# A change to a kernel

A Trainium2 kernel in raw Bass. Each change is traced through the code before it is run; then its result is given, and at the end why.

## The inputs

From the reference program:

~~~python
kernel_name = 'mk_macaron_d1_jaxref_r4_e2ba7e'
~~~

The reference program's inputs, by name, type and shape:

~~~text
L0_attn_x: float32 [8, 512, 256]
L0_attn_Wq: float32 [256, 512]
L0_attn_Wk: float32 [256, 512]
L0_attn_Wv: float32 [256, 512]
L0_attn_betas: float32 [1, 8, 1, 64]
L0_attn_Wo: float32 [512, 256]
L0_ffn_q_w: float32 [256, 256]
L0_ffn_q_b: float32 [256]
L0_ffn_k_w: float32 [256, 128]
L0_ffn_k_b: float32 [128]
L0_ffn_v_w: float32 [256, 128]
L0_ffn_v_b: float32 [128]
L0_ffn_o_w: float32 [256, 256]
L0_ffn_o_b: float32 [256]
L0_ffn_router_w: float32 [256, 8]
L0_ffn_router_b: float32 [8]
L0_ffn_w1: float32 [8, 256, 512]
L0_ffn_b1: float32 [8, 512]
L0_ffn_w2: float32 [8, 512, 256]
L0_ffn_b2: float32 [8, 256]
~~~

## The kernel

This version passes the check below. Parts that the changes do not touch are left out, as marked.

~~~python
from contextlib import ExitStack
import numpy as np
import concourse.bass as bass
from concourse import mybir
from concourse.bass import ds
ALU = mybir.AluOpType
ACT = mybir.ActivationFunctionType
F32 = mybir.dt.float32
BF16 = mybir.dt.bfloat16
I32 = mybir.dt.int32
AX = mybir.AxisListType
P = 128
EPS = 1e-5
def wait(eng, sem, value):
    if not (isinstance(value, int) and value <= 0):
        eng.wait_ge(sem, value)
class Steps:
    def __init__(self, eng, sem, unit, per_unit):
        self.eng, self.sem, self.base, self.per_unit, self.n = eng, sem, unit * per_unit, per_unit, 0
    def own(self, instruction):
        instruction.then_inc(self.sem, 1)
        self.n += 1
        self.eng.wait_ge(self.sem, self.base + self.n)
    def end(self):
        assert self.n == self.per_unit, (self.n, self.per_unit)
LN_STEPS = 6
# ... lines 27 to 37 left out
def ln_refine(dve, s, ve, sd, rs, part):
    if part == 0:
        s.own(dve.tensor_tensor(sd[:, :], rs[:, :], rs[:, :], ALU.mult))
        s.own(dve.tensor_tensor(sd[:, :], sd[:, :], ve[:, :], ALU.mult))
    else:
        s.own(dve.tensor_scalar(sd[:, :], sd[:, :], -0.5, 1.5, ALU.mult, ALU.add))
        s.own(dve.tensor_tensor(rs[:, :], rs[:, :], sd[:, :], ALU.mult))
def ln_scale(dve, X, HS, mv, rs, t):
    return dve.tensor_scalar(HS[:, t, :], X[:, t, :], mv[:, t, 0:1], rs[:, t:t + 1], ALU.subtract, ALU.mult)
def region_rows(tokens):
    return tokens + P
def attend_and_route(nc, new_sem, tag, nth, x_in, xr_out, xs, bank, ident, tri, w, scratch, routing, dims,
                     fold):
    B, S, D, H, HD, KPH, E, F = dims
    T, DC, FC = S // P, D // P, F // P
    QUARTERS, HALVES = 4, 2
    HQ = H // QUARTERS
    PARTS = 3
    TERMS = [(0, 0), (1, 0), (2, 0), (0, 1), (1, 1), (0, 2)]
    K_MAX = 96
    K_EXP = K_MAX + PARTS
    PV_W = 32
    SC = H * T
# ... lines 61 to 81 stand in the diff
        def sem(name):
            return new_sem(f"ffn_{name}")
        X, HS, XR = sb("x", [P, T, D]), sb("hs", [P, T, D]), sb("xr", [P, T, D])
        stats = sb("stats", [P, T, 6])
        mv = sb("mv", [P, T, 2])
        ve, lg, sd, rs = sb("ve", [P, T]), sb("lg", [P, T]), sb("sd", [P, T]), sb("rs", [P, T])
        carrier = sb("carrier", [P, 1])
        hsT = sb("hsT", [P, DC, S])
        qf, kf = sb("qf", [P, S]), sb("kf", [P, S])
        qres, kres = sb("qres", [P, S]), sb("kres", [P, S])
        q3, k3 = sb("q3", [P, PARTS, S], BF16), sb("k3", [P, PARTS, S], BF16)
        QS = [sb(f"QS{i}", [K_EXP, H, S], BF16) for i in range(2)]
        KS = [sb(f"KS{i}", [K_EXP, H, S], BF16) for i in range(2)]
        V = [sb(f"V{i}", [P, T, H, PV_W]) for i in range(2)]
        M = sb("M", [P, T, H])
        mres = sb("mres", [P, T, HH])
        m3 = sb("m3", [P, T, PARTS, HH], BF16)
        mT = sb("mT", [PARTS * HH, S], BF16)
        PT = sb("PT", [P, 8, S])
        PVS = sb("PVS", [P, HALVES, S])
        rec = sb("rec", [P, T, H])
        AO = [sb(f"AO{i}", [P, T, H * KPH]) for i in range(2)]
        aoT = sb("aoT", [P, S])
# ... lines 105 to 116 left out
        zero, half = sb("zero", [P, 1]), sb("half", [P, T])
        pool_carrier = sb("pool_carrier", [P, 1])
        x_loaded, xr_ready, xr_stored = sem("x_loaded"), sem("xr_ready"), sem("xr_stored")
        var_ready, log_ready, rs_ready, hs_ready = sem("var_ready"), sem("log_ready"), sem("rs_ready"), sem("hs_ready")
        hsT_filled, hsT_ready = sem("hsT_filled"), sem("hsT_ready")
        q_filled, k_filled, v_filled = sem("q_filled"), sem("k_filled"), sem("v_filled")
        q_ready, k_ready, v_ready = sem("q_ready"), sem("k_ready"), sem("v_ready")
# ... lines 124 to 130 stand in the diff
        pvT_filled, ao_ready = sem("pvT_filled"), sem("ao_ready")
        aoT_filled, aoT_ready = sem("aoT_filled"), sem("aoT_ready")
        router_filled, logits_ready, ex_ready = sem("router_filled"), sem("logits_ready"), sem("ex_ready")
        chosen_ready, prefix_filled, rows_ready, rows_stored = (
            sem("chosen_ready"), sem("prefix_filled"), sem("rows_ready"), sem("rows_stored"))
        pads_ready, pads_stored = sem("pads_ready"), sem("pads_stored")
        dve_front, dve_scm, dve_post, pool_front = sem("dve_front"), sem("dve_scm"), sem("dve_post"), sem("pool_front")
# ... lines 138 to 146 left out
        SCE, SIDE, PVB, SCM = bank[0:2], bank[2:4], bank[4], bank[5:8]
        def run_turns(eng, turn, after_first=None, after_second=None, after_third=None):
            turn(None, None, START, None)
            if after_first is not None and fold is not None:
                after_first()
            turn(None, START, START + 1, None)
            if after_second is not None and fold is not None:
                after_second()
# ... lines 155 to 166 stand in the diff
            if par is not None:
                return (par + offset) % 2
            return unit % 2 if unit is not None else None
        block = ctx.enter_context(nc.Block())
        @block.sync
        def _(sp):
            def load(a):
                sp.dma_start(X[:, :, :], x_in[a - START].rearrange("(t p) d -> p t d", p=P)).then_inc(x_loaded, 16)
            def stack_half(a, half, par, free):
# ... lines 176 to 179 left out
                heads = slice(half * H // 2, (half + 1) * H // 2)
                for n, (i, j) in enumerate(TERMS):
                    at = slice(n * KPH, (n + 1) * KPH)
                    for to, source in ((QS[par], q_scr[i]), (KS[par], k_scr[j])):
# ... lines 184 to 196 stand in the diff
                    wait(sp, half_loaded[1], f * HALF)
                    if not isinstance(f, int) or f + 1 < END:
                        load(f + 1)
                    sp.wait_ge(q3_ready, f + 1)
                    sp.dma_start(q_scr.rearrange("c r t -> r c t"), q3[:, :, :]).then_inc(split_stored, 16)
                    sp.wait_ge(k3_ready, f + 1)
                    sp.dma_start(k_scr.rearrange("c r t -> r c t"), k3[:, :, :]).then_inc(split_stored, 16)
                if s is not None:
                    maxima(s, 0, par_s)
                if f is not None:
# ... lines 207 to 214 stand in the diff
            if fold is not None:
                fold["load"](sp)
            run_turns(sp, turn)
            sp.wait_ge(xr_stored, 16 * END)
            sp.wait_ge(m_stored, 16 * HALVES * END)
            sp.wait_ge(split_stored, 32 * END)
            sp.wait_ge(rows_stored, ROWS * END)
            sp.wait_ge(pads_stored, 16 * E * (nth + 1))
        @block.gpsimd
        def _(pool):
# ... lines 225 to 227 left out
            def prepare_stacks(i, done):
                pool.memset(QS[i][0:K_MAX, :, :], 0.0).then_inc(init, 1)
                pool.memset(KS[i][0:K_MAX, :, :], 0.0).then_inc(init, 1)
                pool.wait_ge(init, INIT - N_INIT + done + 2)
                pool.memset(KS[i][K_MAX:K_EXP, :, :], 1.0).then_inc(init, 1)
# ... lines 233 to 240 left out
            nothing = zero[:, :].to_broadcast([P, S])
            def residual(a):
                pool.wait_ge(hs_ready, a + 1)
                wait(pool, xr_stored, a * 16)
                pool.tensor_tensor(XR[:, :, :], HS[:, :, :], half[:, :].unsqueeze(2).to_broadcast([P, T, D]),
                                   ALU.mult).then_inc(xr_half, 1)
                pool.wait_ge(xr_half, a + 1)
                pool.tensor_tensor(XR[:, :, :], XR[:, :, :], X[:, :, :], ALU.add).then_inc(xr_ready, 1)
            def split(a):
                s = Steps(pool, pool_front, a, 6)
                wait(pool, split_stored, a * 32)
                for whole, rest, parts, ready, done in ((qf, qres, q3, q_ready, q3_ready), (kf, kres, k3, k_ready, k3_ready)):
                    pool.wait_ge(ready, a + 1)
                    s.own(pool.tensor_tensor(parts[:, 0, :], whole[:, :], nothing, ALU.add))
                    s.own(pool.tensor_tensor(rest[:, :], whole[:, :], parts[:, 0, :], ALU.subtract))
                    s.own(pool.tensor_tensor(parts[:, 1, :], rest[:, :], nothing, ALU.add))
                    pool.tensor_tensor(parts[:, 2, :], rest[:, :], parts[:, 1, :], ALU.subtract).then_inc(done, 1)
                s.end()
            def send_rows(a, par):
                pool.wait_ge(ao_ready, (a + 1) * 2)
# ... lines 261 to 271 left out
            def turn(e, s, f, p, par=None):
                if f is not None:
                    residual(f)
                    split(f)
                if p is not None:
                    send_rows(p, parity(p, 1, par))
                if s is None and p is None:
                    prepare_stacks(1, 6)
# ... lines 280 to 285 left out
            run_turns(pool, turn, after_second=complete_biases)
# ... lines 287 to 292 left out
        def _(act):
            def root(a):
                ln_root(act, ve, lg, rs, var_ready, log_ready, rs_ready, a)
            def evacuate_hsT(a):
                for c in range(DC):
                    act.wait_ge(hsT_filled, a * DC + c + 1)
                    act.activation(hsT[:, c, :], SIDE[c], ACT.Copy).then_inc(hsT_ready, 1)
            def evacuate_qk(a):
                wait(act, q3_ready, a)
                act.wait_ge(q_filled, a + 1)
                act.activation(qf[:, :], SIDE[0][:, :], ACT.Identity, bias=w["q_bs"][:, 0:1],
# ... lines 304 to 306 left out
                act.activation(kf[:, :], SIDE[1][:, :], ACT.Identity, bias=w["k_b"][:, 0:1]).then_inc(k_ready, 1)
            def evacuate_aoT(a):
                act.wait_ge(aoT_filled, a + 1)
                act.activation(aoT[:, :], SIDE[0][:, :], ACT.Copy).then_inc(aoT_ready, 1)
            def router_exp(a):
                act.wait_ge(logits_ready, a + 1)
                act.activation(L[:, :, :], L[:, :, :], ACT.Exp).then_inc(ex_ready, 1)
            def pv_out(a, half):
                if half == 0:
                    wait(act, pvT_filled, a * 2)
                act.wait_ge(pv_used, a * SC + (half + 1) * PER_HALF)
# ... lines 318 to 320 left out
            def turn(e, s, f, p, par=None):
                for g in range(GROUPS):
                    if e is not None:
                        for i in range(g * HQ, (g + 1) * HQ):
                            act.wait_ge(sce_filled, e * SC + i + 1)
                            wait(act, pv_used, e * SC + i - 7)
                            act.activation(PT[:, i % 8, :], SCE[i % 2][:, :], ACT.Exp).then_inc(probs_ready, 1)
                    if f is not None and g in FRONT:
                        FRONT[g](f)
                    if p is not None and g in POST:
                        POST[g](p)
                    if e is not None and g == HH:
                        pv_out(e, 0)
                if e is not None:
                    pv_out(e, 1)
# ... lines 336 to 344 left out
            run_turns(act, turn, after_first=evacuate_folds)
        @block.vector
        def _(dve):
            def evacuate_v(a, par, n):
                if n == 0:
                    wait(dve, pv_used, (a - 1) * SC)
                    dve.wait_ge(v_filled, a + 1)
                to = V[par][:, :, :, :].rearrange("p t (g two) c -> p t g two c", two=2)
                source = SIDE[1].rearrange("p (t g two k) -> p t g two k", t=T, two=2, k=KPH)
                bias = w["v_b"][:, :].rearrange("p (g two k) -> p g two k", two=2, k=KPH)
                last = dve.tensor_tensor(to[:, :, :, n, n * PV_S:n * PV_S + KPH], source[:, :, :, n, :],
                                         bias[:, :, n, :].unsqueeze(1).to_broadcast([P, T, HH, KPH]), ALU.add)
                if n == 1:
                    last.then_inc(v_ready, 1)
            def statistics(a, s, n):
                if n == 0:
                    dve.wait_ge(x_loaded, a * 16 + 16)
                one = dve.bn_stats(stats[:, n, :], X[:, n, :])
# ... lines 363 to 372 left out
                if n >= 2:
                    ln_refine(dve, s, ve, sd, rs, n - 2)
            def normalise(a, s, n):
                one = ln_scale(dve, X, HS, mv, rs, n)
# ... lines 377 to 398 stand in the diff
                        return
                    dve.wait_ge(pvT_filled, a * 2 + n + 1)
                    out = SIDE[n].rearrange("p (t h c) -> p t h c", t=2, c=PV_S)
                    ts = slice(2 * n, 2 * n + 2)
                    s.own(dve.reciprocal(rec[:, ts, :], out[:, :, :, KPH]))
                    dve.tensor_tensor(AO[par][:, ts, :].rearrange("p t (h k) -> p t h k", k=KPH), out[:, :, :, 0:KPH],
                                      rec[:, ts, :].unsqueeze(3).to_broadcast([P, 2, H, KPH]),
                                      ALU.mult).then_inc(ao_ready, 1)
                return piece
            per_token = small[:, :].unsqueeze(2).to_broadcast([P, T, E])
            def logits(a, s, n, par):
                if n < HQ - 1:
                    return
                dve.wait_ge(router_filled, a + 1)
                s.own(dve.tensor_tensor(L[:, :, :], SIDE[1][:, 0:T * E].rearrange("p (t e) -> p t e", e=E),
                                        w["logit_b"][:, :].unsqueeze(1).to_broadcast([P, T, E]), ALU.add))
                s.own(dve.tensor_reduce(small[:, :], L[:, :, :], AX.X, ALU.max))
                dve.tensor_tensor(L[:, :, :], L[:, :, :], per_token, ALU.subtract).then_inc(logits_ready, 1)
            other = pr[:, :, :].unsqueeze(2).to_broadcast([P, T, E, E])
            this = pr[:, :, :].unsqueeze(3).to_broadcast([P, T, E, E])
            def compare_experts(a, s, n, par):
                if n == 0:
                    dve.wait_ge(ex_ready, a + 1)
                    s.own(dve.tensor_reduce(small[:, :], L[:, :, :], AX.X, ALU.add))
                if n == 1:
                    s.own(dve.reciprocal(small[:, :], small[:, :]))
                    s.own(dve.tensor_tensor(pr[:, :, :], L[:, :, :], per_token, ALU.mult))
# ... lines 426 to 429 left out
            def rank_experts(a, s, n, par):
                if n == 0:
                    s.own(dve.tensor_tensor(eq[:, :, :, :], eq[:, :, :, :],
                                            tri[:, :, :].unsqueeze(1).to_broadcast([P, T, E, E]), ALU.mult))
                if n == 1:
                    s.own(dve.tensor_tensor(gt[:, :, :, :], gt[:, :, :, :], eq[:, :, :, :], ALU.add))
                if n == 2:
                    s.own(dve.tensor_reduce(rank[:, :, :], gt[:, :, :, :], AX.X, ALU.add))
# ... lines 438 to 441 left out
            def weigh_experts(a, s, n, par):
                if n == 0:
                    s.own(dve.scalar_tensor_tensor(comb[:, :, :], rank[:, :, :], 1.5, pr[:, :, :], ALU.is_lt, ALU.mult))
                    s.own(dve.tensor_reduce(small[:, :], comb[:, :, :], AX.X, ALU.add))
# ... lines 446 to 448 left out
                if n == 2:
                    s.own(dve.tensor_tensor(comb[:, :, :], comb[:, :, :], per_token, ALU.mult))
                if n < HQ - 1:
                    return
                s.own(dve.tensor_tensor(picked[:, :, :, :], hot[:, :, :, :],
                                        comb[:, :, :].unsqueeze(2).to_broadcast([P, T, 2, E]), ALU.mult))
                s.own(dve.tensor_reduce(weights[:, :, :], picked[:, :, :, :], AX.X, ALU.add))
                s.own(dve.tensor_scalar(CW[:, ds((a - START) * T, T), :], weights[:, :, :], OUT_SCALE, None, ALU.mult))
            def place(a, s, n, par):
                if n == 0:
                    dve.wait_ge(prefix_filled, a + 1)
                    prefix = SIDE[0][:, 0:T * E].rearrange("p (t e) -> p t e", e=E)
                    s.own(dve.tensor_tensor(row[:, :, :], prefix,
                                            start_row[:, :].unsqueeze(1).to_broadcast([P, T, E]), ALU.add))
                    s.own(dve.tensor_tensor(start_row[:, :], start_row[:, :], SIDE[0][:, T * E:(T + 1) * E], ALU.add))
# ... lines 464 to 466 left out
                s.own(dve.tensor_tensor(picked[:, :, :, :], hot[:, :, :, :],
                                        row[:, :, :].unsqueeze(2).to_broadcast([P, T, 2, E]), ALU.mult))
                s.own(dve.tensor_reduce(rows_f[:, :, :], picked[:, :, :, :], AX.X, ALU.add))
                s.own(dve.tensor_scalar(ROW[:, ds((a - START) * T, T), :], rows_f[:, :, :], 0.0, None, ALU.add))
                dve.tensor_copy(rows_i[:, :, :], rows_f[:, :, :]).then_inc(rows_ready, 1)
            FRONT = {0: statistics, 1: deviation, 2: refine, 3: normalise}
# ... lines 473 to 479 stand in the diff
                    for i in range(g * HQ, (g + 1) * HQ):
                        if s is not None:
                            maximum(s, i)
                        if s is not None and i < 2:
                            evacuate_v(s, parity(s, 1, par), i)
                        if f is not None and g in FRONT:
# ... lines 486 to 499 stand in the diff
            for i in range(2):
                last = dve.memset(V[i][:, :, :, :], 0.0)
            dve.memset(chosen[:, T, :], 0.0)
            s.own(last)
# ... lines 504 to 511 left out
            run_turns(dve, turn, after_third=await_biases)
            s.own(dve.tensor_tensor(pad_f[:, :], start_row[:, :], w["partition"][:, 0:1].to_broadcast([P, E]), ALU.add))
            dve.tensor_copy(pad_i[:, :], pad_f[:, :]).then_inc(pads_ready, 1)
            s.end()
        @block.tensor
        def _(pe):
            def turn_hs(a, n):
                c, first = n // 2, n % 2 * 2
# ... lines 520 to 525 stand in the diff
                    last.then_inc(hsT_filled, 1)
            def project_qk(a, n):
                if n == 0:
                    pe.wait_ge(hsT_ready, (a + 1) * DC)
                filled, weight = ((q_filled, w["q_w"]), (k_filled, w["k_w"]))[n // 2]
                c = n % 2
                last = pe.matmul(SIDE[n // 2][:, :], weight[:, c, :], hsT[:, c, :], start=(c == 0), stop=(c == DC - 1))
                if c == DC - 1:
                    last.then_inc(filled, 1)
            def release_front(a, n):
                if n == 0:
# ... lines 537 to 542 stand in the diff
                if t == T - 1:
                    last.then_inc(v_filled, 1)
            def turn_pv(a, t, par):
                if t == 0:
                    pe.wait_ge(pvs_ready, (a + 1) * HALVES)
                if t == 2:
                    pe.wait_ge(v_ready, min(a + 3, END) if isinstance(a, int) else a + 3)
                for half in range(HALVES):
                    at = (t % 2 * HALVES + half) * P
                    last = pe.transpose(SIDE[t // 2][:, at:at + P], PVS[:, half, t * P:(t + 1) * P], ident[:, :])
                if t % 2:
                    last.then_inc(pvT_filled, 1)
            def turn_ao(a, t, par):
                if t == 0:
                    pe.wait_ge(ao_ready, (a + 1) * 2)
                last = pe.transpose(SIDE[0][:, t * P:(t + 1) * P], AO[par][:, t, :], ident[:, :])
# ... lines 559 to 563 left out
            def router(a, t, par):
                last = pe.matmul(SIDE[1][:, t * E:(t + 1) * E], aoT[:, t * P:(t + 1) * P], w["logit_w"][:, :],
# ... lines 566 to 568 left out
            def prefix(a, n, par):
                if n == 0:
                    pe.wait_ge(chosen_ready, a + 1)
                    pe.matmul(SIDE[0][:, 0:(T + 1) * E], w["before_b"][:, :], chosen[:, :, :].rearrange("p t e -> p (t e)"),
                              start=True, stop=False)
                last = pe.matmul(SIDE[0][:, (n + 1) * E:(T + 1) * E].rearrange("p (t e) -> p t e", e=E), w["ones_b"][:, :],
# ... lines 575 to 577 left out
            def release_post(a, n, par):
                if n == 0:
                    pe.wait_ge(logits_ready, a + 1)
                    pe.wait_ge(rows_ready, a + 1)
            FRONT = {5: turn_hs, 6: project_qk, 7: release_front, 15: project_v}
# ... lines 583 to 600 stand in the diff
                last.then_inc(mT_filled, 1)
            def score(a, i, par):
                q, j = divmod(i, PER_Q)
                t, h = j // HQ, head(q, j % HQ)
                if i % PER_HALF == 0:
                    pe.wait_ge(m_loaded[i // PER_HALF], a * 16 + 16)
                wait(pe, probs_ready, a * SC + i - 1)
                pe.matmul(SCE[i % 2][:, :], KS[par][0:K_EXP, h, t * P:(t + 1) * P], QS[par][0:K_EXP, h, :],
                          start=True, stop=True).then_inc(sce_filled, 1)
            def weigh(a, i, par):
                q, j = divmod(i, PER_Q)
                t, hq = j // HQ, j % HQ
                if i % PER_HALF == 0:
                    wait(pe, pvs_ready, a * HALVES + i // PER_HALF)
                pe.wait_ge(probs_ready, a * SC + i + 1)
                pe.matmul(PVB[hq * PV_W:(hq + 1) * PV_W, :], V[par][:, t, head(q, hq), :], PT[:, i % 8, :],
                          start=(t == 0 and q % 2 == 0), stop=(t == T - 1 and q % 2 == 1)).then_inc(pv_used, 1)
            def turn(e, s, f, p, par=None):
                par_e, par_s = parity(e, 0, par), parity(s, 1, par)
                if e is not None:
                    pe.wait_ge(v_ready, e + 1)
                for g in range(GROUPS):
                    for i in range(g * HQ, (g + 1) * HQ):
                        if e is not None:
                            score(e, i, par_e)
                        if s is not None:
                            score_for_max(s, i, par_s)
                        if p is not None and g in POST:
# ... lines 629 to 635 stand in the diff
                            weigh(e, i, par_e)
# ... lines 637 to 644 stand in the diff
                last.then_inc(owT_filled, 1)
                pe.wait_ge(owT_ready, 1)
                pe.wait_ge(wide_ready, 1)
                for at, left in ((0, fold["owT"]), (E, fold["o_b_wide"])):
# ... lines 649 to 667 left out
            run_turns(pe, turn, after_first=fold_weights, after_second=release_folds)
def tile_tables(nc, new_sem, tag, nth, w, tri, routing, tokens, E, NT, load):
# ... lines 670 to 673 left out
    with ExitStack() as ctx:
# ... lines 675 to 689 left out
        def _(dve):
            s = Steps(dve, step, nth, 21)
            own = s.own
            j = w["tile"][:, :]
            own(dve.tensor_tensor(count[:, :], start_row[:, :], w["region"][:, :], ALU.subtract))
            own(dve.tensor_tensor(above[:, :, :], count[:, :].unsqueeze(2).to_broadcast([P, E, RUNGS]),
                                  w["rung"][:, :].unsqueeze(1).to_broadcast([P, E, RUNGS]), ALU.is_gt))
            own(dve.tensor_reduce(tiles[:, :], above[:, :, :], AX.X, ALU.add))
            own(dve.tensor_tensor(low[:, :, :], tri[:, :, :], tiles[:, :].unsqueeze(1).to_broadcast([P, E, E]), ALU.mult))
            own(dve.tensor_reduce(ends[:, :], low[:, :, :], AX.X, ALU.add))
# ... lines 700 to 704 left out
            own(dve.tensor_reduce(expert[:, :], past[:, :, :], AX.X, ALU.add))
            own(dve.tensor_tensor(work[:, :, :], past[:, :, :],
                                  tiles[:, :].unsqueeze(1).to_broadcast([P, NT, E]), ALU.mult))
            own(dve.tensor_reduce(first[:, :], work[:, :, :], AX.X, ALU.add))
            own(dve.tensor_tensor(first[:, :], jj[:, :], first[:, :], ALU.subtract))
            own(dve.tensor_scalar(at[:, :], expert[:, :], float(REG), None, ALU.mult))
            own(dve.scalar_tensor_tensor(at[:, :], first[:, :], float(P), at[:, :], ALU.mult, ALU.add))
            dve.tensor_copy(tables[:, 0, :], expert[:, :])
            own(dve.tensor_copy(tables[:, 1, :], at[:, :]))
            own(dve.tensor_scalar(tiles[:, :], tiles[:, :], -float(P), float(REG), ALU.mult, ALU.add))
            own(dve.tensor_tensor(unused[:, :, :], ROW[:, :, :].rearrange("p t n -> p (t n)").unsqueeze(2).to_broadcast([P, PAIRS, E - 1]),
                                  w["region"][:, 1:E].unsqueeze(1).to_broadcast([P, PAIRS, E - 1]), ALU.is_ge))
            own(dve.tensor_tensor(unused[:, :, :], unused[:, :, :],
                                  tiles[:, 0:E - 1].unsqueeze(1).to_broadcast([P, PAIRS, E - 1]), ALU.mult))
            own(dve.tensor_reduce(less[:, :], unused[:, :, :], AX.X, ALU.add))
            own(dve.tensor_tensor(IDX[:, :, :].rearrange("p t n -> p (t n)"), ROW[:, :, :].rearrange("p t n -> p (t n)"),
                                  less[:, :], ALU.subtract))
            s.end()
def experts(nc, new_sem, tag, nth, xs, ys, bank, ident, w, loaded, load_rest, routing, dims, NT):
    B, S, D, H, HD, KPH, E, F = dims
# ... lines 725 to 729 left out
    with ExitStack() as ctx:
        def sb(name, shape, dt=F32):
            return ctx.enter_context(nc.sbuf_tensor(f"{tag}_{name}", shape, dt))
        def sem(name):
            return new_sem(f"moe_{name}")
# ... lines 735 to 737 left out
        Y = sb("y", [P, 2, D])
# ... lines 739 to 744 left out
        XB, HB, OB = bank[0:2], bank[2:4], bank[6:8]
        def run_slots(eng, slot):
# ... lines 747 to 750 left out
            with eng.Fori(0, n) as k:
                for odd in range(2):
                    slot(peeled + odd, k)
            for s in range(peeled + 2 * n, NT + STAGES - 1):
                slot(s, 0)
        def live(s, k, stage):
            return 0 <= s - stage < NT or not isinstance(k, int)
# ... lines 758 to 851 left out
def combine(nc, new_sem, tag, nth, xr, ys, x_out, routing, dims):
    B, S, D = dims[0:3]
    T = S // P
    BASE = nth * B
    GATHERED = 2 * T * 16
    IDX, CW = routing["IDX"], routing["CW"]
    with ExitStack() as ctx:
        def sb(name, shape, dt=F32):
            return ctx.enter_context(nc.sbuf_tensor(f"{tag}_{name}", shape, dt))
        def sem(name):
            return new_sem(f"combine_{name}")
        XR = [sb(f"xr{i}", [P, T, D]) for i in range(2)]
        R = [sb(f"rows{i}", [P, T, 2, D]) for i in range(2)]
        Y = [sb(f"y{i}", [P, T, D]) for i in range(2)]
# ... lines 866 to 876 left out
        def _(sp):
# ... lines 878 to 887 left out
            with sp.Fori(0, B // 2 - 1) as k:
# ... lines 889 to 891 left out
            for i in range(2):
                store(B // 2 - 1, i)
            for i in range(2):
                sp.wait_ge(y_stored[i], 16 * ((BASE + B) // 2 + 1))
        @block.gpsimd
        def _(pool):
# ... lines 898 to 903 left out
            with pool.Fori(0, B // 2) as k:
# ... lines 905 to 915 left out
        def _(dve):
# ... lines 917 to 920 left out
            def add(k, i):
# ... lines 922 to 926 left out
                for n in range(2):
                    for t in range(T):
                        last = dve.scalar_tensor_tensor(Y[i][:, t, :], R[i][:, t, n, :], cw[i][:, t, n:n + 1],
                                                        Y[i][:, t, :] if n else XR[i][:, t, :], ALU.mult, ALU.add)
# ... lines 931 to 935 left out
            with dve.Fori(0, B // 2 - 1) as k:
# ... lines 937 to 941 left out
            for i in range(2):
                add(B // 2 - 1, i)
def attention_pass(nc, new_sem, tag, xr, ys, x_mid, x_out, bank, ident, ident_b, w, load, routing,
                   B, S, D, H, DK, LSEG):
    T, DC, NSEG, PAIRS = S // P, D // P, S // LSEG, H // 2
# ... lines 947 to 953 left out
    FRONT, PER_TILE = LN_STEPS + 1, 6
# ... lines 955 to 962 left out
    assert len(PLACES) == 2 * SLOTS and len(ORDER) == sum(COUNT.values())
    with ExitStack() as ctx:
        def sb(name, shape, dt=F32):
            return ctx.enter_context(nc.sbuf_tensor(f"{tag}_{name}", shape, dt))
        def sem(name):
            return new_sem(f"{tag}_{name}")
        R = sb("rows", [P, T, 2, D])
        idx, cw = sb("idx", [P, T, 2], I32), sb("cw", [P, T, 2])
        zero, pool_carrier = sb("zero", [P, 1]), sb("pool_carrier", [P, 1])
        X, XR, HS, Y = sb("x", [P, T, D]), sb("xr", [P, T, D]), sb("hs", [P, T, D]), sb("y", [P, T, D])
# ... lines 973 to 975 left out
        hsT = sb("hsT", [P, DC, S])
        qk = [sb(f"qk{i}", [P, QK, S]) for i in range(2)]
        sqk = [sb(f"sqk{i}", [P, QK, S]) for i in range(2)]
        low = sb("low", [P, 2, S])
# ... lines 980 to 1006 left out
        SC, AMB, LB, OB, RING = bank[0:2], bank[2:4], bank[4], bank[5], bank[6:8]
        def ring(kind, i):
            return ORDER.index((kind, i)) % 2
        def run_turns(eng, turn):
            turn(None, 0, 1)
            turn(0, 1, 0)
            with eng.Fori(0, (B - 4) // 2) as k:
                for odd in range(2):
                    b = k * 2 + (1 + odd)
                    turn(b, b + 1, (1 + odd) % 2)
            for b in range(1 + (B - 4) // 2 * 2, B):
                turn(b, b + 1 if b + 1 < B else None, b % 2)
        def has_beyond(n):
            return n is not None and (not isinstance(n, int) or n + 1 < B)
        block = ctx.enter_context(nc.Block())
        @block.sync
        def _(sp):
            def load_x(a):
                sp.dma_start(X[:, :, :], xr[a].rearrange("(t p) d -> p t d", p=P)).then_inc(x_loaded, 16)
            def turn(b, n, par):
                if b is not None:
                    wait(sp, y_ready, b * T)
                    sp.dma_start(XR[:, :, :], x_mid[b].rearrange("(t p) d -> p t d", p=P)).then_inc(xr_loaded, 16)
                if n is not None:
                    sp.wait_ge(mid_ready, n + 1)
                    sp.dma_start(x_mid[n].rearrange("(t p) d -> p t d", p=P), X[:, :, :]).then_inc(mid_stored, 16)
                    sp.wait_ge(mid_stored, n * 16 + 16)
                if has_beyond(n):
                    wait(sp, hs_ready, n + 1)
                    load_x(n + 1)
                if b is not None:
                    wait(sp, y_ready, b * T + T)
                    sp.dma_start(x_out[b].rearrange("(t p) d -> p t d", p=P), Y[:, :, :]).then_inc(y_stored, 16)
            load_x(0)
            load(sp, la_loaded)
            run_turns(sp, turn)
            sp.wait_ge(y_stored, 16 * B)
        @block.gpsimd
        def _(pool):
# ... lines 1046 to 1063 left out
            def turn(b, n, par):
                if has_beyond(n):
                    gather(n + 1)
            pool.wait_ge(init, INIT)
            gather(0)
            run_turns(pool, turn)
        @block.scalar
        def _(act):
# ... lines 1072 to 1098 left out
            def turn(b, n, par):
                for slot in range(SLOTS):
                    if b is not None and slot < T:
                        act.wait_ge(s_ready, b * T + slot + 1)
                        act.activation(SS[:, slot % 2, :, :], SS[:, slot % 2, :, :], ACT.Exp,
                                       scale=SCALE).then_inc(e_ready, 1)
                    if n is not None:
                        evacuate(*PLACES[2 * slot][0], n, 1 - par)
                    if b is not None and slot >= 2:
                        g = b * T + (slot - 2)
                        act.wait_ge(attT_filled, g + 1)
                        wait(act, o_filled, g)
                        act.activation(attT[:, :, :].rearrange("p c i -> p (c i)"), OB, ACT.Copy).then_inc(attT_ready, 1)
                    if n is not None:
                        prepare(2 * slot, n, 1 - par)
                    if b is not None and 1 <= slot <= T:
                        g = b * T + (slot - 1)
                        for half in range(2):
                            act.wait_ge(pbT_filled, g * 2 + half + 1)
                            if half == 0:
                                wait(act, l_filled, g)
                            act.activation(PBT[:, half * PAIRS:(half + 1) * PAIRS, :].rearrange("p h i -> p (h i)"),
                                           (LB, OB)[half], ACT.Copy).then_inc(pbT_ready, 1)
                    if n is not None:
                        prepare(2 * slot + 1, n, 1 - par)
                    if has_beyond(n) and slot == T:
                        root(n + 1)
# ... lines 1126 to 1130 left out
            run_turns(act, turn)
        @block.vector
        def _(dve):
# ... lines 1134 to 1137 left out
            def combine_rows(a, s):
# ... lines 1139 to 1141 left out
                for n in range(2):
                    for t in range(T):
                        last = dve.scalar_tensor_tensor(X[:, t, :], R[:, t, n, :], cw[:, t, n:n + 1], X[:, t, :],
                                                        ALU.mult, ALU.add)
# ... lines 1146 to 1149 left out
                if not isinstance(a, int) or a + 1 < B:
                    call_for_rows(a + 1)
            def variance(a, s):
                for t in range(T):
                    last = dve.bn_stats(stats[:, t, :], X[:, t, :])
# ... lines 1155 to 1157 left out
            def normalise(a, s):
# ... lines 1159 to 1162 left out
                for t in range(T):
                    last = ln_scale(dve, X, HS, mv, rs, t)
                last.then_inc(hs_ready, 1)
                s.end()
            def subtract_maximum(t, g, s):
                dve.wait_ge(s_filled, g + 1)
                for n in range(2):
                    sc = SC[n][:, 0:PAIRS * LSEG].rearrange("p (h j) -> p h j", j=LSEG)
                    last = dve.tensor_reduce(mx[:, n * PAIRS:(n + 1) * PAIRS], sc, AX.X, ALU.max)
                s.own(last)
                for n in range(2):
                    sc = SC[n][:, 0:PAIRS * LSEG].rearrange("p (h j) -> p h j", j=LSEG)
                    last = dve.tensor_tensor(SS[:, t % 2, n * PAIRS:(n + 1) * PAIRS, :], sc,
                                             mx[:, n * PAIRS:(n + 1) * PAIRS].unsqueeze(2).to_broadcast([P, PAIRS, LSEG]),
                                             ALU.subtract)
# ... lines 1178 to 1184 left out
            def probabilities(t, g, s):
                dve.wait_ge(e_ready, g + 1)
                s.own(dve.tensor_reduce(rr[:, :], SS[:, t % 2, :, :], AX.X, ALU.add))
                s.own(dve.reciprocal(rr[:, :], rr[:, :]))
                wait(dve, pbT_filled, (g - 1) * 2)
                for n in range(2):
                    half = slice(n * LSEG, (n + 1) * LSEG)
                    last = dve.tensor_tensor(PB[t % 2][half, :, half], SS[half, t % 2, :, :],
                                             rr[half, :].unsqueeze(2).to_broadcast([LSEG, H, LSEG]), ALU.mult)
                last.then_inc(pb_ready, 1)
            def from_memory(t, g, s):
# ... lines 1196 to 1201 left out
                for n in range(2):
                    am = AMB[n][:, 0:PAIRS * VW].rearrange("p (c v) -> p c v", v=VW)
                    last = dve.tensor_tensor(by_head[:, n, :, :], am[:, :, 0:DK],
                                             rz[:, n, :].unsqueeze(2).to_broadcast([P, PAIRS, DK]), ALU.mult)
# ... lines 1206 to 1231 left out
            def turn(b, n, par):
                s = Steps(dve, dve_tile, b, PER_TILE * T) if b is not None else None
                beyond = Steps(dve, dve_front, n + 1, FRONT) if has_beyond(n) else None
                for slot in range(SLOTS):
                    tile = b is not None and slot < T
                    if tile:
                        subtract_maximum(slot, b * T + slot, s)
                    if tile:
                        from_memory(slot, b * T + slot, s)
                        probabilities(slot, b * T + slot, s)
                    if n is not None:
                        prepare(2 * slot, n, 1 - par)
                    if b is not None and slot >= 2:
                        put_out(slot - 2, b, b * T + (slot - 2))
                    if n is not None:
                        prepare(2 * slot + 1, n, 1 - par)
                    if b is not None and 1 <= slot <= T:
                        add_up(slot - 1, b * T + (slot - 1), s)
                    if has_beyond(n) and slot >= T - 1:
                        (combine_rows, variance, normalise)[slot - (T - 1)](n + 1, beyond)
                for steps in (s, beyond):
                    if steps is not None:
                        steps.end()
# ... lines 1255 to 1261 left out
            dve.tensor_scalar(w["omg"][:, :], w["gate"][:, :], -1.0, 1.0, ALU.mult, ALU.add).then_inc(gate_step, 1)
# ... lines 1263 to 1268 left out
        def _(pe):
# ... lines 1270 to 1326 left out
            def item(kind, i, n, par):
# ... lines 1328 to 1351 left out
                if kind == "mem":
# ... lines 1353 to 1356 left out
                    t, rows = i // 2, slice((i % 2) * LSEG, (i % 2 + 1) * LSEG)
# ... lines 1358 to 1362 left out
            def turn(b, n, par):
                if b is not None:
                    pe.wait_ge(drained["mem"], (b + 1) * U)
                for slot in range(SLOTS):
                    if b is not None and slot < T:
                        score(slot, b * T + slot, par)
                        recall(slot, b * T + slot, par)
                    places = PLACES[2 * slot] if n is not None else []
                    for kind, i in places[:1]:
                        item(kind, i, n, 1 - par)
                    if b is not None and slot >= 2:
                        turn_out(b * T + (slot - 2))
                    for kind, i in places[1:]:
                        item(kind, i, n, 1 - par)
                    if b is not None and slot >= 2:
                        project_out(b * T + (slot - 2))
                    if b is not None and 1 <= slot <= T:
                        turn_probabilities(slot - 1, b * T + (slot - 1))
                    for kind, i in PLACES[2 * slot + 1] if n is not None else []:
                        item(kind, i, n, 1 - par)
                    if b is not None and 1 <= slot <= T:
                        weigh(slot - 1, b * T + (slot - 1), par)
# ... lines 1385 to 1387 left out
def macaron(nc, x, Wq, Wk, Wv, betas, Wo, q_w, q_b, k_w, k_b, v_w, v_b, o_w, o_b,
            router_w, router_b, w1, b1, w2, b2, out):
    B, S, D = x.shape
    E, _, F = w1.shape
    H = 16
    LAT = k_w.shape[1]
    KPH, HD = LAT // H, D // H
    AH, ADK = betas.shape[1], betas.shape[3]
    LSEG = 64
# ... lines 1397 to 1401 left out
    with ExitStack() as ctx:
# ... lines 1403 to 1405 left out
        def sem(name):
            if name not in semaphores:
                semaphores[name] = ctx.enter_context(nc.semaphore(name))
            return semaphores[name]
        bank = [ctx.enter_context(nc.psum_tensor(f"bank{i}", [P, 512], F32))[:, :] for i in range(8)]
# ... lines 1411 to 1425 left out
        xr = nc.dram_tensor("xr", (B, S, D), F32, kind="Internal").ap()
# ... lines 1427 to 1435 left out
        def load_and_make():
            with ExitStack() as inner:
# ... lines 1438 to 1480 left out
                def _(dve):
# ... lines 1482 to 1492 left out
                    dve.tensor_scalar(w["q_bs"][:, :], w["q_bs"][:, :], 1.0 / float(np.sqrt(KPH)), None,
                                      ALU.mult).then_inc(made, 1)
# ... lines 1495 to 1536 left out
        with ExitStack() as inner:
# ... lines 1538 to 1547 left out
            attention_pass(nc, sem, "la", xr, ys, x1, x2, bank, ident, w["ident_b"], la, load_la, routing, B, S, D, AH, ADK, LSEG)
# ... lines 1549 to 1569 left out
~~~

## The check

Each version is built for the chip and then run in the instruction-level simulator with its race detector on. The run must end, and the outputs must be finite and agree with the reference within bounds. A version can fail by a data race, a semaphore race, a deadlock, NaN or inf, wrong values, a read of memory that it has not written, or a refusal by the build. The simulator fills memory that was never written with NaN and refuses most reads of bytes that still belong to an earlier tile.

## Change 1, to the kernel above

~~~diff
--- before.py
+++ after.py
@@ -61,21 +61,17 @@
     PER_Q, PER_HALF, HH = SC // QUARTERS, SC // HALVES, H // HALVES
     PV_S = PV_W // 2
     GROUPS = SC // HQ
+    G_LAST, G_FIRST = 0, 12
     SCORE_SCALE = 1.0 / float(np.sqrt(KPH))
     OUT_SCALE = 0.5 * 0.3
     START, END = nth * B, (nth + 1) * B
-    A_FRONT, A_SCM, A_POST = LN_STEPS, 3 * HALVES, 2 + 22
-    PER_UNIT = SC + HALVES
+    A_FRONT, A_SCM, A_POST = LN_STEPS, 3, 2 + 22
     ROWS = 2 * T * 16
     HALF = 2 * len(TERMS) * 16
     q_scr, k_scr, m_scr = scratch
     ROW, CW, start_row = routing["ROW"], routing["CW"], routing["start_row"]
     def head(q, g):
         return q // 2 * HH + g * 2 + q % 2
-    def max_slot(half):
-        return (half + 1) * PER_HALF + min(HQ, SC - (half + 1) * PER_HALF) + half
-    def score_slot(i):
-        return i + sum(1 for half in range(HALVES) if i >= (half + 1) * PER_HALF + HQ)
     with ExitStack() as ctx:
         def sb(name, shape, dt=F32):
             return ctx.enter_context(nc.sbuf_tensor(f"{tag}_{name}", shape, dt))
@@ -124,7 +120,7 @@
         q3_ready, k3_ready = sem("q3_ready"), sem("k3_ready")
         split_stored, half_loaded = sem("split_stored"), [sem(f"half_loaded{i}") for i in range(2)]
         scm_filled, scm_drained = sem("scm_filled"), sem("scm_drained")
-        m3_ready, mT_filled = sem("m3_ready"), sem("mT_filled")
+        m3_ready, mT_filled, mT_ready = sem("m3_ready"), sem("mT_filled"), sem("mT_ready")
         m_stored, m_loaded = sem("m_stored"), [sem(f"m_loaded{half}") for half in range(HALVES)]
         sce_filled, probs_ready = sem("sce_filled"), sem("probs_ready")
         pv_used, pvs_ready = sem("pv_used"), sem("pvs_ready")
@@ -155,12 +151,7 @@
             turn(START, START + 1, START + 2, None)
             if after_third is not None and fold is not None:
                 after_third()
-            full = B - 3
-            with eng.Fori(0, full // 2) as k:
-                for odd in range(2):
-                    b = k * 2 + (START + 1 + odd)
-                    turn(b, b + 1, b + 2, b - 1, (START + 1 + odd) % 2)
-            for b in range(START + 1 + full // 2 * 2, END + 1):
+            for b in range(START + 1, END + 1):
                 turn(b if b < END else None, b + 1 if b + 1 < END else None,
                      b + 2 if b + 2 < END else None, b - 1)
         def parity(unit, offset, par):
@@ -184,13 +175,15 @@
                         sp.dma_start(to[at, heads, :], source.rearrange("(h k) t -> k h t", k=KPH)[:, heads, :]) \
                           .then_inc(half_loaded[half], 16)
             def maxima(a, half, par):
-                sp.wait_ge(scm_drained, a * PER_UNIT + max_slot(half) + 1)
+                sp.wait_ge(mT_ready, a * HALVES + half + 1)
                 sp.dma_start(m_scr[half], mT[:, :]).then_inc(m_stored, 16)
                 sp.wait_ge(m_stored, (a * HALVES + half) * 16 + 16)
                 sp.dma_start(QS[par][K_MAX:K_EXP, half * HH:(half + 1) * HH, :],
                              m_scr[half].rearrange("(c h) t -> c h t", h=HH)).then_inc(m_loaded[half], 16)
             def turn(e, s, f, p, par=None):
-                par_s, par_f = parity(s, 1, par), parity(f, 0, par)
+                par_e, par_s, par_f = parity(e, 0, par), parity(s, 1, par), parity(f, 0, par)
+                if e is not None:
+                    maxima(e, 1, par_e)
                 if f is not None:
                     sp.wait_ge(xr_ready, f + 1)
                     sp.dma_start(xr_out[f - START].rearrange("(t p) d -> p t d", p=P), XR[:, :, :]).then_inc(xr_stored, 16)
@@ -207,8 +200,6 @@
                     if e is None:
                         sp.wait_ge(init, INIT if s is not None else INIT - 3)
                     stack_half(f, 0, par_f, e * SC + SC // 2 if e is not None else None)
-                if s is not None:
-                    maxima(s, 1, par_s)
                 if f is not None:
                     stack_half(f, 1, par_f, (e + 1) * SC if e is not None else None)
             load(START)
@@ -377,22 +368,25 @@
                 if n == T - 1:
                     one.then_inc(hs_ready, 1)
             def maximum(a, i):
-                n = score_slot(i)
                 dve.wait_ge(scm_filled, a * SC + i + 1)
                 h, t = i // T, i % T
-                dve.tensor_reduce(M[:, t, h:h + 1], SCM[n % 3][:, :], AX.X, ALU.max).then_inc(scm_drained, 1)
-            def split_maxima(a, half, s):
+                dve.tensor_reduce(M[:, t, h:h + 1], SCM[(a * SC + i) % 3][:, :], AX.X, ALU.max).then_inc(scm_drained, 1)
+            def split_maxima(a, half, s, n):
                 mh = M[:, :, half * HH:(half + 1) * HH]
-                dve.wait_ge(scm_drained, a * PER_UNIT + score_slot((half + 1) * PER_HALF - 1) + 1)
-                wait(dve, mT_filled, a * HALVES + half)
-                s.own(dve.tensor_scalar(m3[:, :, 0, :], mh, -1.0, None, ALU.mult))
-                s.own(dve.scalar_tensor_tensor(mres[:, :, :], mh, -1.0, m3[:, :, 0, :], ALU.mult, ALU.subtract))
-                s.own(dve.tensor_copy(m3[:, :, 1, :], mres[:, :, :]))
-                dve.tensor_tensor(m3[:, :, 2, :], mres[:, :, :], m3[:, :, 1, :], ALU.subtract).then_inc(m3_ready, 1)
+                if n == 0:
+                    dve.wait_ge(scm_drained, a * SC + (half + 1) * PER_HALF)
+                    wait(dve, mT_filled, a * HALVES + half)
+                    s.own(dve.tensor_scalar(m3[:, :, 0, :], mh, -1.0, None, ALU.mult))
+                if n == 1:
+                    s.own(dve.scalar_tensor_tensor(mres[:, :, :], mh, -1.0, m3[:, :, 0, :], ALU.mult, ALU.subtract))
+                if n == 2:
+                    s.own(dve.tensor_copy(m3[:, :, 1, :], mres[:, :, :]))
+                if n == 3:
+                    dve.tensor_tensor(m3[:, :, 2, :], mres[:, :, :], m3[:, :, 1, :], ALU.subtract).then_inc(m3_ready, 1)
             def evacuate_mT(a, half):
                 dve.wait_ge(mT_filled, a * HALVES + half + 1)
                 wait(dve, m_stored, (a * HALVES + half) * 16)
-                dve.tensor_copy(mT[:, :], SCM[max_slot(half) % 3].bitcast(BF16)[0:PARTS * HH, 0:S]).then_inc(scm_drained, 1)
+                dve.tensor_copy(mT[:, :], SIDE[1].bitcast(BF16)[0:PARTS * HH, 0:S]).then_inc(mT_ready, 1)
             def divide(n):
                 def piece(a, s, i, par):
                     if i != (3 if n == 0 else 1):
@@ -473,7 +467,8 @@
             POST = {1: divide(0), 2: divide(1), 8: logits, 9: compare_experts, 10: rank_experts,
                     11: weigh_experts, 13: place}
             def turn(e, s, f, p, par=None):
-                s_scm = Steps(dve, dve_scm, s, A_SCM) if s is not None else None
+                s_last = Steps(dve, dve_scm, e * HALVES + 1, A_SCM) if e is not None else None
+                s_scm = Steps(dve, dve_scm, s * HALVES, A_SCM) if s is not None else None
                 s_front = Steps(dve, dve_front, f, A_FRONT) if f is not None else None
                 s_post = Steps(dve, dve_post, p, A_POST) if p is not None else None
                 for g in range(GROUPS):
@@ -486,14 +481,15 @@
                             FRONT[g](f, s_front, i % HQ)
                         if p is not None and g in POST:
                             POST[g](p, s_post, i % HQ, parity(p, 1, par))
-                    if s is not None:
-                        if g == HH:
+                        if e is not None and g == G_LAST:
+                            split_maxima(e, 1, s_last, i % HQ)
+                        if s is not None and g == G_FIRST:
+                            split_maxima(s, 0, s_scm, i % HQ)
+                        if e is not None and g == G_LAST + 4 and i % HQ == 1:
+                            evacuate_mT(e, 1)
+                        if s is not None and g == G_FIRST + 2 and i % HQ == 0:
                             evacuate_mT(s, 0)
-                        if g % HH == HH - 1:
-                            split_maxima(s, g // HH, s_scm)
-                if s is not None:
-                    evacuate_mT(s, 1)
-                for steps in (s_scm, s_front, s_post):
+                for steps in (s_last, s_scm, s_front, s_post):
                     if steps is not None:
                         steps.end()
             s = Steps(dve, dve_pads, nth, 4)
@@ -520,6 +516,7 @@
                 if n == 0:
                     pe.wait_ge(hs_ready, a + 1)
                     wait(pe, v_ready, a)
+                    wait(pe, mT_ready, (a - 1) * HALVES)
                 for t in (first, first + 1):
                     last = pe.transpose(SIDE[c][:, t * P:(t + 1) * P], HS[:, t, c * P:(c + 1) * P], ident[:, :])
                 if first:
@@ -537,6 +534,8 @@
                     pe.wait_ge(q_ready, a + 1)
                     pe.wait_ge(k_ready, a + 1)
             def project_v(a, t):
+                if t == 0:
+                    wait(pe, mT_ready, (a - 1) * HALVES + 1)
                 for c in range(DC):
                     last = pe.matmul(SIDE[1][:, t * P:(t + 1) * P], hsT[:, c, t * P:(t + 1) * P],
                                      w["v_w"][:, c, :], start=(c == 0), stop=(c == DC - 1))
@@ -583,18 +582,15 @@
             POST = {1: turn_pv, 3: turn_ao, 4: release_ao, 8: router,
                     12: prefix, 14: release_post}
             def score_for_max(a, i, par):
-                n = score_slot(i)
-                if i % (SC // 2) == 0:
-                    pe.wait_ge(half_loaded[i // (SC // 2)], (a + 1) * HALF)
-                wait(pe, scm_drained, a * PER_UNIT + (n - 2 if n >= 3 else 0))
+                if i % PER_HALF == 0:
+                    pe.wait_ge(half_loaded[i // PER_HALF], (a + 1) * HALF)
+                wait(pe, scm_drained, a * SC + i - 2)
                 h, t = i // T, i % T
-                pe.matmul(SCM[n % 3][:, :], QS[par][0:K_MAX, h, t * P:(t + 1) * P], KS[par][0:K_MAX, h, :],
+                pe.matmul(SCM[(a * SC + i) % 3][:, :], QS[par][0:K_MAX, h, t * P:(t + 1) * P], KS[par][0:K_MAX, h, :],
                           start=True, stop=True).then_inc(scm_filled, 1)
             def turn_maxima(a, half):
-                n = max_slot(half)
-                pe.wait_ge(scm_drained, a * PER_UNIT + n - 2)
                 pe.wait_ge(m3_ready, a * HALVES + half + 1)
-                rows = SCM[n % 3].bitcast(BF16)
+                rows = SIDE[1].bitcast(BF16)
                 for t in range(T):
                     last = pe.transpose(rows[0:PARTS * HH, t * P:(t + 1) * P],
                                         m3[:, t, :, :].rearrange("p c h -> p (c h)"), w["ident_b"][:, :])
@@ -629,7 +625,14 @@
                             POST[g](p, i % HQ, parity(p, 1, par))
                         if f is not None and g in FRONT:
                             FRONT[g](f, i % HQ)
-                    if s is not None and g == HH:
+                    if e is not None and g == G_LAST + 3:
+                        pe.wait_ge(v_ready, min(e + 2, END) if isinstance(e, int) else e + 2)
+                        if p is not None:
+                            pe.wait_ge(ao_ready, (p + 1) * 2)
+                        turn_maxima(e, 1)
+                    if s is not None and g == G_FIRST + 1:
+                        if p is not None:
+                            pe.wait_ge(logits_ready, p + 1)
                         turn_maxima(s, 0)
                     if e is not None and g >= 1:
                         for i in range((g - 1) * HQ, g * HQ):
@@ -637,8 +640,6 @@
                 if e is not None:
                     for i in range((GROUPS - 1) * HQ, GROUPS * HQ):
                         weigh(e, i, par_e)
-                if s is not None:
-                    turn_maxima(s, 1)
             def fold_weights():
                 for c in range(DC):
                     last = pe.transpose(SCE[0][:, c * P:(c + 1) * P], w["o_w"][:, c * P:(c + 1) * P], ident[:, :])
~~~

### Trace

1. The diff, hunk by hunk.
 - Constants: G_LAST=0, G_FIRST=12, A_SCM=3. PER_UNIT, max_slot and score_slot are removed.
 - New semaphore mT_ready.
 - run_turns loses its Fori and becomes a Python loop of integer turns.
 - SP: maxima waits on mT_ready. Half 1 moves to the start of the next turn as maxima(e, 1, par_e).
 - DVE: the SCM index becomes (a*SC+i)%3. split_maxima is cut in four pieces, and evacuate_mT reads SIDE[1] (bank 3).
 - DVE turn: s_last and s_scm, with pieces at g=0 and g=12 and evacuations at g=4 and g=14.
 - PE: mT_ready waits in turn_hs and project_v, new score_for_max waits, turn_maxima writes SIDE[1] at g=3 (e, half 1) and g=13 (s, half 0).

2. Sizes. H=16, and the AO transpose needs H*KPH=128, so KPH=8. S=512 gives T=4. Then SC=64, HQ=4, GROUPS=16, PER_HALF=32, HH=8, and PARTS*HH=24 rows.

3. run_turns. The first three turns stay as they were, then b runs from START+1 to END. Does parity survive? With par None it is unit%2, and the old loop passed (START+1+odd)%2 with offset 1 for s and p, which is the same number. `x_in[a - START]` and `ds((a - START) * T, T)` accept integers, as the old first turns and tail used them. The modulo-3 slot needs an integer `a`, which explains the unrolling.

4. SCM ring. Matmul k=a*64+i uses slot k%3 and waits `scm_drained >= k-2`, meaning reductions 0..k-3 have finished, k-3 being the slot's previous reader. Since 64%3=1, slots continue across units: k=63 uses slot 0 and k=64 slot 1, whose last user is 61, and the wait is 62. For k=0..2 the integer wait is skipped. Only `maximum` increments scm_drained now, 64 per unit, so bases match for nth=1 as well.

5. Is M intact when half 1 is split a turn late? In turn e, DVE runs maximum(s,0), writing head 0, then piece n=0 with `wait_ge(scm_drained, e*64+64)`. It reads heads 8..15. Heads 8.. are rewritten from i=32, after pieces at i=0..3. Half 0 is read at g=12 after wait s*64+32, and heads 0..7 are rewritten only next turn. These bytes hold.

6. Steps counts. s_last has unit 2e+1, base 6e+3, reaching 6e+6. s_scm has unit 2s=2e+2, base 6e+6, reaching 6e+9. The preceding turn's s_scm ended at 6e+3. Each piece set calls own three times, so end() holds. In the first s turn only s_scm exists, base 6*START.

7. m3 and mres. Piece (e,1) waits mT_filled >= 2e+1, which is turn_maxima(e,0) at g=13 of the turn before. Piece (s,0) waits 2e+2, which is turn_maxima(e,1) at g=3. The m3_ready sequence (e,1)=2e+2, then (s,0)=2e+3, equals PE's waits `a*HALVES+half+1`. Dependent pieces are joined by own waits, so no same-engine read is stale.

8. mT buffer and m_scr. evacuate (e,1) waits m_stored (2e+1)*16, from maxima(e,0) last turn. Evacuate (s,0) waits (2e+2)*16, from maxima(e,1) at the start of SP's turn. Each DRAM write is followed by its full wait. m_scr[1]'s previous read is covered because PE waited m_loaded[1] at score(e-1,32) before it issued turn_maxima(e,1), and mT_ready follows from that. m_scr[0] is covered by score(e,0) in the same way.

9. QS rows 96..98. maxima(e,1) writes heads 8..15 of QS[par_e] while score(e,i<32) reads heads 0..7; `head(q,g)` gives 0..7 for q=0,1. score(e,32) waits m_loaded[1] >= e*16+16. score_for_max reads only rows 0..95. The f stacking of the same parity touches rows below 48 and has its sce_filled guards.

10. Bank 3, first window (PE g=3). Earlier contents: V of s=e+1, read by DVE at i=0,1 and guarded by v_ready >= min(e+2,END); turn_pv output, read by divide(1), guarded by ao_ready (p+1)*2. Both waits stand before the transposes. With p None only V was there.

11. Who overwrites after that? turn_hs(f) at g=5 waits mT_ready (f-1)*2 = 2e+2, exactly (e,1). When f is None (e=END-2 and END-1), router(p) at g=8 writes SIDE[1] with no printed mT_ready wait: a race? At i=32 PE runs score(e,32) before the POST call, and this waits m_loaded[1], which SP produces only after mT_ready 2e+2. PE is in order, so the router is behind the evacuation.

12. Bank 3, second window (PE g=13). k projection was released at g=7 by k_ready. The router output is guarded by logits_ready p+1. project_v(f) at g=15 waits (f-1)*2+1=2s+1, which is (s,0). With f None the next writer is turn_pv in the following turn at g=1, behind score(e,0), whose m_loaded[0] wait comes after mT_ready 2s+1. Accumulation groups in bank 3 (k at g=6, V at g=15) are not open at g=3 or g=13, so clearing has_written harms nothing. Each transpose writes 128 contiguous bf16 elements, whole aligned words, as the Trainium skill's PSUM page requires for a 2-byte transpose.

13. Deadlock, middle turn. PE g=3 needs DVE g=0..2: DVE needs scm_filled up to 10, already issued. PE g=5 needs DVE i=17, while PE has issued through i=19 plus i=20. PE g=8 needs SP maxima(e,1), first in its turn; SP's previous item needs sce_filled e*64, all issued by PE last turn. PE g=13 needs m3 pieces at i=48..51. PE g=15 needs DVE i=56, needing m_stored from maxima(e,1). place at g=13 needs prefix at PE g=12. No cycle appears.

14. SP order. Does the later maxima(s,0), now after DVE g=14, starve anyone in the turn? stack_half(f,0) follows it and is needed only at next turn's score_for_max. load(f+1) comes earlier and waits half_loaded[1] of the previous unit. The q_scr rewrite follows q3_ready, which follows PE's g=6 projection and so the half_loaded[0] wait at i=0. That chain is unbroken.

15. Edges. First turn: mT_ready waits are -2 and -1, skipped for START=0; for nth=1 they are 2B-2 and 2B-1, reached earlier. Turn e=END-1 with s None: DVE pieces at g=0 wait scm_drained END*64, PE v_ready END. m_stored ends at 32*END, as the last SP wait asks. The fold code's remaining lines are left out, but the turn beside it already used SIDE and SCM. One more semaphore is added; the total cannot be formed.

16. No fault follows from the printed lines. The riskiest new access is the router's write to bank 3 in the turns without f, closed by `pe.wait_ge(m_loaded[i // PER_HALF], a * 16 + 16)` ahead of it. The forecast is a pass.

Verdict before the run: it passes the check (chance of passing: 85 in 100).

### Result

The version passed the check. It also gave the right result on a Trainium2 chip.

## Why change 1 passed

A near version failed with a data race:

~~~text
PsumBankConflict: PSUM bank conflict (core 0): PE WRITE(bank5) and the earlier DVE READ(bank5) both use PSUM bank 5, partitions 0-31, and nothing orders them: the earlier instruction is DVE instruction #123 and engine PE is only synchronized with DVE instructions through #121.
Prior Instruction I-2879 : DVE TensorReduce wait:S[ffn_scm_filled]>=64 out=[dt.float32@f1_M_set+63:[[64, 128], [1, 1]]] in=[dt.float32@bank5_set:[[512, 128], [1, 512]]] op=AluOpType.max axis=AxisListType.X  update:S[ffn_scm_drained]++1
[cut]
~~~

From that version to this one:

~~~diff
--- before.py
+++ after.py
@@ -371,5 +371,5 @@
                 dve.wait_ge(scm_filled, a * SC + i + 1)
                 h, t = i // T, i % T
-                dve.tensor_reduce(M[:, t, h:h + 1], SCM[i % 3][:, :], AX.X, ALU.max).then_inc(scm_drained, 1)
+                dve.tensor_reduce(M[:, t, h:h + 1], SCM[(a * SC + i) % 3][:, :], AX.X, ALU.max).then_inc(scm_drained, 1)
             def split_maxima(a, half, s, n):
                 mh = M[:, :, half * HH:(half + 1) * HH]
@@ -587,5 +587,5 @@
                 wait(pe, scm_drained, a * SC + i - 2)
                 h, t = i // T, i % T
-                pe.matmul(SCM[i % 3][:, :], QS[par][0:K_MAX, h, t * P:(t + 1) * P], KS[par][0:K_MAX, h, :],
+                pe.matmul(SCM[(a * SC + i) % 3][:, :], QS[par][0:K_MAX, h, t * P:(t + 1) * P], KS[par][0:K_MAX, h, :],
                           start=True, stop=True).then_inc(scm_filled, 1)
             def turn_maxima(a, half):
~~~

The fragile place is the unit boundary of the three-bank SCM ring. The old code used `PER_UNIT = SC + HALVES`, 66 positions, a multiple of 3, so each unit could restart at slot 0. Moving the maxima transposes out of SCM leaves 64 scores per unit, and 64 % 3 = 1.

PE now waits `wait(pe, scm_drained, a * SC + i - 2)`. With k = a*64+i, that covers reductions 0 to k-3, so a slot is safe only if its last reader is reduction k-3 or an earlier one. `SCM[(a * SC + i) % 3]`, in both the reduction and the matmul, makes this true across units. For unit 1, i=0, k=64 takes slot 1, last read by reduction 61, and the wait is 62. The integer `a` for this modulo comes from the plain `for b in range(START + 1, END + 1)`.

The near version used `SCM[i % 3]`. Reduction 63 and the next unit's matmul 0 both used slot 0, which is bank 5, while the wait of 62 covered only reductions 0 to 61. The message shows this: the reader waits `S[ffn_scm_filled]>=64`, writes M+63 (t=3, h=15), is DVE #123, and PE is synchronized only through #121. The PE write is likely unit 1's first score; its id is cut. Only i=0 was exposed there: i=1 and i=2 wait for 63 and 64, enough for reductions 61 and 62.

The run's message gives the rule: two engines' accesses to one PSUM bank and partitions must be ordered. The PSUM skill page says such a collision is a hardware error. A chip run of the near version: not run.

The trace in hindsight. The forecast was right. Step 4 decided it: "k=63 uses slot 0 and k=64 slot 1, whose last user is 61, and the wait is 62" recounts exactly, and it is the boundary where the near version raced. Steps 10 to 12 also close the bank 3 windows with printed waits, among them the router behind `m_loaded[1]`. Step 3's "explains the unrolling" is an inference about intent. Step 15 leaves the fold lines and the semaphore total open; the pass settles both for the simulator and the build, and the separate chip run gave the right result.

To carry over. When a ring's entries per unit change and the slot is indexed modulo the depth, check whether the new count is a multiple of the depth. If it is not, in a three-slot ring like this one a "two behind" wait alone holds over the unit boundary only when the slot comes from the running index on both the writer and the reader.
